# A change to a kernel

A Trainium2 kernel in raw Bass. Each change is traced through the code before it is run; then its result is given, and at the end why.

## The inputs

From the reference program:

~~~python
kernel_name = 'mk_flamingo_gated_d1_seqx_r8_644ce1'
~~~

The reference program's inputs, by name, type and shape:

~~~text
x: float32 [32, 64, 128]
ctx_1024: float32 [32, 64, 128]
itok_BxS2_0_99: int32 [32, 64]
g_xattn: float32 [1]
g_ffn: float32 [1]
L0_xattn_Wq: float32 [128, 128]
L0_xattn_Wk: float32 [128, 128]
L0_xattn_Wv: float32 [128, 128]
L0_xattn_Wo: float32 [128, 128]
L0_xattn_bo: float32 [128]
L0_ffn_router_weight: float32 [16, 128]
L0_ffn_router_bias: float32 [16]
L0_ffn_w_gate: float32 [16, 64, 128]
L0_ffn_w_up: float32 [16, 64, 128]
L0_ffn_w_down: float32 [16, 128, 64]
~~~

## The kernel

This version passes the check below. Parts that the changes do not touch are left out, as marked.

~~~python
from contextlib import ExitStack
import numpy as np
import concourse.bass as bass
from concourse import mybir
F32 = mybir.dt.float32
F32R = mybir.dt.float32r
BF16 = mybir.dt.bfloat16
I32 = mybir.dt.int32
ALU = mybir.AluOpType
ACT = mybir.ActivationFunctionType
AX = mybir.AxisListType
P = 128
B, S, D = 32, 64, 128
H, HD = 16, 8
E, I = 16, 64
NT = B * S // P
HH = H // 2
HP = H // 2
EP = E // 2
GT = 4
NG = NT // GT
NU = NT // 2
UN = 2 * P
ROUTE_STEPS = 39
LOOP_FROM, LOOP_TO = 3, NU - 2
GN = GT * P
NEG = -1000000000.0
NPIECE = 3
X_CHUNKS = [(0, 2), (2, 4), (4, 6), (6, 10), (10, NT)]
TOKEN_CHUNKS = [(0, 2), (2, 6), (6, NT)]
LN_EPS = 1e-5
SM_SCALE = float(1.0 / np.sqrt(HD))
GROUPS, PER_GROUP, TOP_K = 4, 4, 4
LAG = 3
RING = LAG + 1
FILL = 6
ROUTED_SCALE = 2.5
def neg_pieces():
    rest, out = np.float32(NEG), []
    for _ in range(NPIECE):
        piece = (rest.reshape(1).view(np.uint32) & np.uint32(0xFFFF0000)).view(np.float32)[0]
        out.append(piece)
        rest = np.float32(rest - piece)
    assert rest == 0
    return out
# ... lines 46 to 57 left out
    before = np.broadcast_to((j < g).astype(np.float32), (P, GROUPS, GROUPS))
    after = np.broadcast_to((j > g).astype(np.float32), (P, GROUPS, GROUPS))
# ... lines 60 to 62 left out
def build(nc, a, out):
    ctx = ExitStack()
    with ctx:
        def sb(name, shape, dt=F32):
            return ctx.enter_context(nc.sbuf_tensor(name, shape, dt))
        def sem(name):
            return ctx.enter_context(nc.semaphore(name))
        def split(buf, widths):
            ends = np.cumsum(widths).tolist()
            return [buf[:, e - w:e] for e, w in zip(ends, widths)]
        tables = sb("tables", [P, P + HH + 1 + 2 * GROUPS * GROUPS])
# ... lines 74 to 81 left out
        rows = sb("rows", [P, P + E + 2])
        bo_rows, rbias, gates = split(rows, [P, E, 2])
        tgates = sb("tgates", [P, 2])
# ... lines 85 to 97 left out
        x1_all = sb("x1_all", [P, NT, D])
# ... lines 99 to 103 left out
        keys_tok = sb("keys_tok", [P, NT, 2, S], I32)
# ... lines 105 to 155 left out
        comb_parts = sb("comb_parts", [P, GT, 2, E])
        combT = sb("combT", [P, NG * GN], F32R)
        silu_g = sb("silu_g", [P, 2, GN])
        gu = sb("gu", [P, 2, GN])
        hid = sb("hid", [P, 2, GN])
        hid_hi = sb("hid_hi", [P, RING, GN], F32R)
        hid_lo = sb("hid_lo", [P, RING, GN], F32R)
        yT = sb("yT", [P, GN])
        y_out = sb("y_out", [P, NT, D])
        ps = [ctx.enter_context(nc.psum_tensor(f"ps_scores{i}", [P, 2, 512], F32)) for i in range(2)]
        ps_pT = [ctx.enter_context(nc.psum_tensor(f"ps_pT{i}", [P, 4, P], F32)) for i in range(2)]
        ps_front = ctx.enter_context(nc.psum_tensor("ps_front", [P, 512], F32))
        ps_back = ctx.enter_context(nc.psum_tensor("ps_back", [P, 512], F32))
        f_xT, f_kT = ps_front[:, 0:UN], ps_front[:, UN:2 * UN]
        f_v, f_qT = ps_front[:, 0:UN], ps_front[:, UN:2 * UN]
        ps_gate = [ps[0][:, 0, :], ps[0][:, 1, :]]
        ps_up = [ps[1][:, 0, :], ps[1][:, 1, :]]
        ps_comb = [ps_pT[0][:, :, :].rearrange("p a b -> p (a b)"), ps_pT[1][:, :, :].rearrange("p a b -> p (a b)")]
        ps_yT, ps_turned = ps_front, ps_back
        ld_tables, ld_wk, ld_w, ld_mask, ld_mask_rest, ld_rows, ld_back = (
            sem("ld_tables"), sem("ld_wk"), sem("ld_w"), sem("ld_mask"), sem("ld_mask_rest"), sem("ld_rows"), sem("ld_back"))
        ld_moe, ld_wd = sem("ld_moe"), sem("ld_wd")
        ld_x = [sem(f"ld_x{c}") for c in range(len(X_CHUNKS))]
        ld_ctx_k, ld_ctx_v = sem("ld_ctx_k"), sem("ld_ctx_v")
        half_set, q_zeroed, v_set, combT_zeroed = sem("half_set"), sem("q_zeroed"), sem("v_set"), sem("combT_zeroed")
        chain = sem("chain")
        var1_ready, rstd1_ready = sem("var1_ready"), sem("rstd1_ready")
        keep_ready, ones_set, neg_ready, tanh_ready, gbo_ready = (
            sem("keep_ready"), sem("ones_set"), sem("neg_ready"), sem("tanh_ready"), sem("gbo_ready"))
        xh_ready, xk_done, xT_ready, kT_ready, k_exp_ready, first_k_exp = (
            sem("xh_ready"), sem("xk_done"), sem("xT_ready"), sem("kT_ready"), sem("k_exp_ready"), sem("first_k_exp"))
        qv_done, q_ready, v_ready, xbo_ready = sem("qv_done"), sem("q_ready"), sem("v_ready"), sem("xbo_ready")
        scores_done, max_ready, sub_ready, probs_ready = (
            sem("scores_done"), sem("max_ready"), sem("sub_ready"), sem("probs_ready"))
        pT_done, pT_ready = sem("pT_done"), sem("pT_ready")
        pv_done, oT_ready, o_turned, o_inv_ready, o_tok_ready = (
            sem("pv_done"), sem("oT_ready"), sem("o_turned"), sem("o_inv_ready"), sem("o_tok_ready"))
        on_turned, onT_ready, wo_done, x1_ready = sem("on_turned"), sem("onT_ready"), sem("wo_done"), sem("x1_ready")
        st2_ready, mv2_ready, var2_ready, rstd2_ready, xh2_ready = (
            sem("st2_ready"), sem("mv2_ready"), sem("var2_ready"), sem("rstd2_ready"), sem("xh2_ready"))
        x2_turned, x2T_ready, x2hi_ready, x2lo_ready, logits_done, elog_ready = (
            sem("x2_turned"), sem("x2T_ready"), sem("x2hi_ready"), sem("x2lo_ready"), sem("logits_done"), sem("elog_ready"))
        whi_ready, wlo_ready = sem("whi_ready"), sem("wlo_ready")
        parts_ready, parts_turned, combT_ready = sem("parts_ready"), sem("parts_turned"), sem("combT_ready")
        gate_done, up_done, comb_done, silu_ready, gu_ready, hid_ready, down_done = (
            sem("gate_done"), sem("up_done"), sem("comb_done"), sem("silu_ready"), sem("gu_ready"),
            sem("hid_ready"), sem("down_done"))
        hid_hi_ready, hid_lo_ready = sem("hid_hi_ready"), sem("hid_lo_ready")
        yT_ready, y_turned, y_ready, y_sent = sem("yT_ready"), sem("y_turned"), sem("y_ready"), sem("y_sent")
        route_step = sem("route_step")
        x_dram = a["x"].rearrange("b s d -> (b s) d").rearrange("(t p) d -> p t d", p=P)
        out_dram = out.rearrange("b s d -> (b s) d").rearrange("(t p) d -> p t d", p=P)
        ctx_dram = a["ctxT"]
        def v_pair(w, h2):
            return w[:, :].rearrange("p (n h d) -> p n h d", h=2, d=HD)[:, :, h2, :]
        block = ctx.enter_context(nc.Block())
        def pipeline(eng, step):
            for u in range(-1, LOOP_FROM):
                step(u)
            with eng.Fori(LOOP_FROM, LOOP_TO) as u:
                step(u)
            for u in range(LOOP_TO, NU + 3):
                step(u)
        def live(u, d):
            return not isinstance(u, int) or 0 <= u + d < NU
        def step_is(u, k):
            return isinstance(u, int) and u == k
        def past(t, k):
            return not isinstance(t, int) or t >= k
        def unit_tiles(u):
            return bass.ds(2 * u, 2)
        def tile_of(buf, u, j):
            return buf[:, bass.ds(2 * u + j, 1), :].squeeze(1)
        def flat(ap):
            return ap.rearrange("p t d -> p (t d)")
        @block.sync
        def _(sp):
            def load_x(c):
                a_, b_ = X_CHUNKS[c]
                sp.dma_start(x_all[:, a_:b_, :], x_dram[:, a_:b_, :]).then_inc(ld_x[c], 16)
            load_x(0)
            def unit_ctx(u):
                return ctx_dram[:, bass.ds(UN * u, UN)].rearrange("d (t p) -> d t p", t=2)
            def step(u):
                if live(u, 1):
                    if past(u, 0):
                        sp.wait_ge(xk_done, u + 1)
                    sp.dma_start(ctx_k[:, :, :], unit_ctx(u + 1)).then_inc(ld_ctx_k, 16)
                if step_is(u, -1):
                    sp.dma_start(tables[:, :], a["c_tables"]).then_inc(ld_tables, 16)
                    for c in range(1, len(X_CHUNKS)):
                        load_x(c)
                    sp.dma_start(w_back[:, :], a["w_back"]).then_inc(ld_back, 16)
                if live(u, 0):
                    if past(u, 1):
                        sp.wait_ge(qv_done, u + 1)
                    sp.dma_start(ctx_v[:, :, :], unit_ctx(u)).then_inc(ld_ctx_v, 16)
                if step_is(u, 0):
                    sp.dma_start(wg_f[:, :], a["wgT"]).then_inc(ld_moe, 16)
                    sp.dma_start(wu_f[:, :], a["wuT"]).then_inc(ld_moe, 16)
                    sp.dma_start(expert_rows_f[:, :, :], a["c_expert_rows"].rearrange("p (q c) -> p q c", q=EP)
                                 ).then_inc(ld_moe, 16)
                    sp.dma_start(wd_f[:, :, :], a["wdT"].rearrange("(q p) d -> p q d", p=P)).then_inc(ld_wd, 16)
            pipeline(sp, step)
            with sp.Fori(0, NG) as g:
                sp.wait_ge(y_ready, g + 1)
                sp.dma_start(out_dram[:, bass.ds(GT * g, GT), :], y_out[:, bass.ds(GT * g, GT), :]).then_inc(y_sent, 16)
            sp.wait_ge(y_sent, 16 * NG)
        @block.scalar
        def _(act):
            act.dma_start(wk[:, :], a["wk"]).then_inc(ld_wk, 16)
            act.dma_start(w_qv[:, :], a["w_qv"]).then_inc(ld_w, 16)
            keys_flat = keys_tok[:, :, :, :].rearrange("p t b k -> p (t b k)")
            act.dma_start(keys_flat[:, 0:UN], a["itok"][0:1, 0:UN].partition_broadcast(P)).then_inc(ld_mask, 16)
            act.dma_start(keys_flat[:, UN:B * S], a["itok"][0:1, UN:B * S].partition_broadcast(P)).then_inc(ld_mask_rest, 16)
            act.dma_start(rows[:, :], a["rows"].partition_broadcast(P)).then_inc(ld_rows, 16)
            def exp_half(u, j, h):
                n = 4 * u + 2 * j + h + 1
                act.wait_ge(sub_ready, n)
                if past(u, 1):
                    act.wait_ge(pT_done, n - 4)
                nc.scalar.activation(probs[:, j, 512 * h:512 * h + 512],
                                     flat(s_sub[:, j, HH * h:HH * h + HH, :]),
                                     ACT.Exp, scale=SM_SCALE).then_inc(probs_ready, 1)
            def probs_out(u, j, h):
                act.wait_ge(pT_done, 4 * u + 2 * j + h + 1)
                if past(u, 1):
                    act.wait_ge(pv_done, u)
                nc.scalar.copy(pT[:, j, 4 * h:4 * h + 4, :], ps_pT[h][:, :, :]).then_inc(pT_ready, 1)
            def q_out(u, j):
                if past(u, 0):
                    act.wait_ge(scores_done, 4 * u + 2 * j + 2)
                for half in range(2):
                    r = slice(64 * half, 64 * half + 64)
                    nc.scalar.copy(q_blk[r, j, :, 64 * half:64 * half + 64],
                                   f_qT[r, P * j:P * j + P].rearrange("p (b q) -> p b q", b=2)).then_inc(q_ready, 1)
            def step(u):
# ... lines 293 to 312 left out
                if live(u, 1):
                    act.wait_ge(xk_done, u + 2)
                    if past(u, 0):
                        act.wait_ge(qv_done, u + 1)
                    nc.scalar.copy(xT[:, :], f_xT).then_inc(xT_ready, 1)
                    if step_is(u, 0):
                        act.wait_ge(ld_moe, 16 * 3)
                        nc.scalar.copy(wg_hi[:, :], wg_f[:, :]).then_inc(whi_ready, 1)
                        nc.scalar.copy(expert_rows[:, :, :], expert_rows_f[:, :, :]).then_inc(whi_ready, 1)
                if live(u, -1):
                    act.wait_ge(pv_done, u)
                    nc.scalar.copy(flat(oT[:, :, :]), ps_back[:, :]).then_inc(oT_ready, 1)
                if step_is(u, NU):
                    act.wait_ge(combT_zeroed, 1)
                    weights_out(0, ps_front)
                    silu(0, 2)
                if live(u, 1):
# ... lines 330 to 333 left out
                    if step_is(u, 0):
                        nc.scalar.copy(wu_hi[:, :], wu_f[:, :]).then_inc(whi_ready, 1)
                    if step_is(u, 1):
                        act.wait_ge(ld_wd, 16)
                        nc.scalar.copy(wd_hi[:, :, :], wd_f[:, :, :]).then_inc(whi_ready, 1)
                if live(u, -1):
                    act.wait_ge(on_turned, u)
                    nc.scalar.copy(flat(onT[:, :, :]), ps_back[:, 0:UN]).then_inc(onT_ready, 1)
                if step_is(u, NU):
                    hid_high(0, 0)
# ... lines 344 to 359 left out
                if live(u, -2):
                    act.wait_ge(x2_turned, u - 1)
                    if live(u, -3):
                        act.wait_ge(logits_done, u - 2)
                        act.wait_ge(x2lo_ready, u - 2)
                    nc.scalar.copy(x2T[:, :], ps_back[:, 0:UN]).then_inc(x2T_ready, 1)
                    act.wait_ge(x2T_ready, u - 1)
                    nc.scalar.copy(x2_hi[:, bass.ds(UN * (u - 2), UN)], x2T[:, :]).then_inc(x2hi_ready, 1)
                if step_is(u, NU):
                    hid_high(0, 1)
                if step_is(u, NU + 1):
                    hid_high(0, 3)
                if step_is(u, -1):
                    act.wait_ge(ld_rows, 16)
                    nc.scalar.activation(tgates[:, :], gates[:, :], ACT.Tanh).then_inc(tanh_ready, 1)
            def weights_out(g, bank):
                act.wait_ge(parts_turned, g + 1)
                nc.scalar.copy(combT[0:2 * E, bass.ds(GN * g, GN)], bank[0:2 * E, :]).then_inc(combT_ready, 1)
            def silu(g, q):
                n = EP * g + q
                act.wait_ge(gate_done, n + 1)
                if past(n, 2):
                    act.wait_ge(gu_ready, n - 1)
                nc.scalar.activation(silu_g[:, q % 2, :], ps_gate[q % 2], ACT.Silu).then_inc(silu_ready, 1)
            def hid_high(g, q):
                n = EP * g + q
                act.wait_ge(hid_ready, n + 1)
                if past(n, RING):
                    act.wait_ge(down_done, n - RING + 1)
                nc.scalar.copy(hid_hi[:, q % RING, :], hid[:, q % 2, :]).then_inc(hid_hi_ready, 1)
            def yT_out(g):
                act.wait_ge(down_done, EP * (g + 1))
                if past(g, 1):
                    act.wait_ge(y_turned, g)
                nc.scalar.copy(yT[:, :], ps_yT[:, :]).then_inc(yT_ready, 1)
            pipeline(act, step)
            for q in range(FILL, EP - 1):
                silu(0, q)
                hid_high(0, q - 1)
            late_logits = exp_logit[:, NT - GT:NT, :]
            act.wait_ge(elog_ready, NU)
            nc.scalar.activation(late_logits, late_logits, ACT.Exp, scale=-1.0).then_inc(elog_ready, 1)
            silu(0, EP - 1)
            hid_high(0, EP - 2)
            def group(g):
                for q in range(EP):
                    if q == LAG:
                        yT_out(g - 1)
                    silu(g, q)
                    if q == 0:
                        weights_out(g, ps_turned)
                        hid_high(g - 1, EP - 1)
                    else:
                        hid_high(g, q - 1)
            group(1)
            with act.Fori(2, NG) as g:
                group(g)
            hid_high(NG - 1, EP - 1)
            yT_out(NG - 1)
        @block.gpsimd
        def _(pool):
            nc.gpsimd.memset(minus_half[:, :], -0.5).then_inc(half_set, 1)
            nc.gpsimd.memset(ones[:, :], 1.0).then_inc(ones_set, 1)
            nc.gpsimd.memset(v_blk[:, :, :, :], 0.0).then_inc(v_set, 1)
            pool.wait_ge(v_set, 1)
            nc.gpsimd.memset(v_blk[0:64, :, :, 16:17], 1.0).then_inc(v_set, 1)
            nc.gpsimd.memset(v_blk[64:128, :, :, 17:18], 1.0).then_inc(v_set, 1)
            pool.wait_ge(v_set, 3)
            nc.gpsimd.memset(q_blk[:, :, :, :], 0.0).then_inc(q_zeroed, 1)
            pool.wait_ge(half_set, 1)
            def rstd1_of(c):
                pool.wait_ge(var1_ready, c + 1)
                k = slice(*X_CHUNKS[c])
                nc.gpsimd.tensor_tensor(rstd1[:, k], var1[:, k], minus_half[:, k], ALU.pow).then_inc(rstd1_ready, 1)
            def weights_lo(k):
                pool.wait_ge(whi_ready, (1, 3, 4)[k // 2])
                w = slice(512 * (k % 2), 512 * (k % 2) + 512)
                f, hi, lo = ((wg_f[:, w], wg_hi[:, w], wg_lo[:, w]), (wu_f[:, w], wu_hi[:, w], wu_lo[:, w]),
                             (flat(wd_f[:, :, :])[:, w], flat(wd_hi[:, :, :])[:, w], flat(wd_lo[:, :, :])[:, w]))[k // 2]
                nc.gpsimd.tensor_tensor(lo, f, hi.bitcast(F32), ALU.subtract).then_inc(wlo_ready, 1)
            def hid_low(g, q):
                n = EP * g + q
                pool.wait_ge(hid_hi_ready, n + 1)
                if past(n, RING):
                    pool.wait_ge(down_done, n - RING + 1)
                nc.gpsimd.tensor_tensor(hid_lo[:, q % RING, :], hid[:, q % 2, :], hid_hi[:, q % RING, :].bitcast(F32),
                                        ALU.subtract).then_inc(hid_lo_ready, 1)
            def expand(u, j):
                if past(u, 0):
                    pool.wait_ge(scores_done, 4 * u + 2 * j + 2)
                nc.gpsimd.tensor_tensor(k_exp[:, j, :, :, :],
                                        kT[:, j, :, :].unsqueeze(2).broadcast_to([P, 2, HH, S]),
                                        head_mask[:, :].unsqueeze(1).unsqueeze(3).broadcast_to([P, 2, HH, S]),
                                        ALU.mult).then_inc(k_exp_ready, 2 if step_is(u, -1) else 1)
            def step(u):
                if live(u, -2):
                    pool.wait_ge(var2_ready, u - 1)
                    nc.gpsimd.tensor_tensor(rstd2[:, :], var2[:, :], minus_half[:, 0:2], ALU.pow).then_inc(rstd2_ready, 1)
                if step_is(u, 0):
                    rstd1_of(2)
                if step_is(u, 1) or step_is(u, 2):
                    weights_lo(2 * u - 2)
                if step_is(u, NU - 2):
                    weights_lo(4)
                if step_is(u, NU):
                    hid_low(0, 0)
                if step_is(u, NU + 1):
                    hid_low(0, 1)
                    hid_low(0, 2)
                if step_is(u, NU + 2):
                    hid_low(0, 4)
                if live(u, 1):
                    pool.wait_ge(kT_ready, u + 2)
                    if not step_is(u, -1):
                        expand(u, 0)
                if step_is(u, 1) or step_is(u, 2):
                    rstd1_of(u + 2)
                if step_is(u, 0):
                    pool.wait_ge(gbo_ready, 1)
                if live(u, 0):
                    tiles = unit_tiles(u)
                    nc.gpsimd.tensor_tensor(x1_all[:, tiles, :], x_all[:, tiles, :],
                                            gbo[:, :].unsqueeze(1).broadcast_to([P, 2, D]), ALU.add).then_inc(xbo_ready, 1)
                if live(u, 1):
                    expand(u, 1)
                if step_is(u, -1):
                    rstd1_of(1)
                if step_is(u, 1) or step_is(u, 2):
                    weights_lo(2 * u - 1)
                if step_is(u, NU - 2):
                    weights_lo(5)
                if live(u, -2):
                    pool.wait_ge(x2hi_ready, u - 1)
                    cols = bass.ds(UN * (u - 2), UN)
                    nc.gpsimd.tensor_tensor(x2_lo[:, cols], x2T[:, :], x2_hi[:, cols].bitcast(F32),
                                            ALU.subtract).then_inc(x2lo_ready, 1)
                if step_is(u, NU + 1):
                    hid_low(0, 3)
            rstd1_of(0)
            nc.gpsimd.memset(combT[:, :].bitcast(F32), 0.0).then_inc(combT_zeroed, 1)
            pool.wait_ge(ld_tables, 16)
            pipeline(pool, step)
            for q in range(FILL - 1, EP):
                hid_low(0, q)
            with pool.Fori(1, NG) as g:
                for q in range(EP):
                    hid_low(g, q)
        @block.vector
        def _(dve):
            links = [0]
            def link(instruction):
                links[0] += 1
                instruction.then_inc(chain, 1)
                dve.wait_ge(chain, links[0])
            def stats1(c):
                dve.wait_ge(ld_x[c], 16)
                for t in range(*X_CHUNKS[c]):
                    last = nc.vector.bn_stats(stats[:, t, :], x_all[:, t, :])
                link(last)
                for t in range(*X_CHUNKS[c]):
                    last = nc.vector.bn_aggr(mv1[:, t, :], stats[:, t, :])
                link(last)
                k = slice(*X_CHUNKS[c])
                nc.vector.tensor_scalar(var1[:, k], mv1[:, k, 1], LN_EPS, None, ALU.add).then_inc(var1_ready, 1)
            stats1(0)
            def find_kept(c):
                t = slice(*TOKEN_CHUNKS[c])
                nc.vector.tensor_scalar(keep[:, t, :, :], keys_tok[:, t, :, :], 0.0, None, ALU.not_equal
                                        ).then_inc(keep_ready, 1)
            def find_padding(c):
                t = slice(*TOKEN_CHUNKS[c])
                nc.vector.tensor_scalar(neg_rows[:, t, :, :], keys_tok[:, t, :, :], 0.0, neg_col[:, :],
                                        ALU.is_equal, ALU.mult).then_inc(neg_ready, 1)
            def scores_max(u, j, h):
                dve.wait_ge(scores_done, 4 * u + 2 * j + h + 1)
                nc.vector.tensor_reduce(s_max[:, j, HH * h:HH * h + HH],
                                        ps[j][:, h, :].rearrange("p (h k) -> p h k", k=S),
                                        AX.X, ALU.max).then_inc(max_ready, 1)
            def scores_sub(u, j, h):
                n = 4 * u + 2 * j + h + 1
                dve.wait_ge(max_ready, n)
                if past(u, 1):
                    dve.wait_ge(probs_ready, n - 4)
                nc.vector.tensor_tensor(s_sub[:, j, HH * h:HH * h + HH, :],
                                        ps[j][:, h, :].rearrange("p (h k) -> p h k", k=S),
                                        s_max[:, j, HH * h:HH * h + HH].unsqueeze(2).broadcast_to([P, HH, S]),
                                        ALU.subtract).then_inc(sub_ready, 1)
            def route(g):
                n = [0]
                def done(instruction):
                    n[0] += 1
                    instruction.then_inc(route_step, 1)
                def then():
                    dve.wait_ge(route_step, ROUTE_STEPS * g + n[0])
                tiles = bass.ds(GT * g, GT)
                dve.wait_ge(elog_ready, 2 * g + 2 if isinstance(g, int) else NU + 1)
                if past(g, 1):
                    dve.wait_ge(parts_turned, g)
# ... lines 558 to 655 left out
                nc.vector.tensor_tensor(comb_parts[:, :, 1, :], comb[:, :, :], comb_hi[:, :, :].bitcast(F32),
                                        ALU.subtract).then_inc(parts_ready, 1)
                assert n[0] == ROUTE_STEPS, n[0]
            def finish(g):
                dve.wait_ge(y_turned, g + 1)
                tiles = bass.ds(GT * g, GT)
                nc.vector.scalar_tensor_tensor(out=flat(y_out[:, tiles, :]), in0=ps_turned[:, :], scalar=tgates[:, 1:2],
                                               in1=flat(x1_all[:, tiles, :]), op0=ALU.mult, op1=ALU.add
                                               ).then_inc(y_ready, 1)
            def routing(steps, k):
                for _ in range(k):
                    next(steps, None)
            def silu_times_up(g, q):
                n = EP * g + q
                dve.wait_ge(silu_ready, n + 1)
                dve.wait_ge(up_done, n + 1)
                if past(n, 2):
                    dve.wait_ge(hid_ready, n - 1)
                nc.vector.tensor_tensor(gu[:, q % 2, :], silu_g[:, q % 2, :], ps_up[q % 2], ALU.mult).then_inc(gu_ready, 1)
            def weighted(g, q):
                n = EP * g + q
                dve.wait_ge(gu_ready, n + 1)
                dve.wait_ge(comb_done, n + 1)
                if past(n, 2):
                    dve.wait_ge(hid_lo_ready, n - 1)
                nc.vector.tensor_tensor(hid[:, q % 2, :], gu[:, q % 2, :], ps_comb[q % 2], ALU.mult).then_inc(hid_ready, 1)
            def pair(g, q):
                silu_times_up(g, q)
                weighted(g, q)
            route0, route1 = route(0), route(1)
            def step(u):
# ... lines 687 to 706 left out
                if live(u, -2):
                    for j in range(2):
                        last = nc.vector.bn_aggr(mv2[:, j, :], stats2[:, j, :])
                    last.then_inc(mv2_ready, 1)
                    dve.wait_ge(mv2_ready, u - 1)
                    nc.vector.tensor_scalar(var2[:, :], mv2[:, :, 1], LN_EPS, None, ALU.add).then_inc(var2_ready, 1)
                if step_is(u, NU - 2) or step_is(u, NU - 1):
                    routing(route0, 2)
                if step_is(u, NU):
                    routing(route0, ROUTE_STEPS)
                    silu_times_up(0, 0)
                    routing(route1, 5)
                if step_is(u, NU + 1):
                    pair(0, 2)
                    routing(route1, 3)
                if live(u, 0):
                    scores_max(u, 0, 1)
                    scores_sub(u, 0, 1)
                if step_is(u, NU - 2) or step_is(u, NU - 1):
                    routing(route0, 1)
                if step_is(u, 1) or step_is(u, 2):
                    stats1(u + 2)
                if step_is(u, 0):
                    find_padding(2)
                    dve.wait_ge(tanh_ready, 1)
                    nc.vector.tensor_scalar(gbo[:, :], bo_rows[:, :], tgates[:, 0:1], None, ALU.mult).then_inc(gbo_ready, 1)
                if step_is(u, -1):
                    dve.wait_ge(ld_mask, 16)
                    dve.wait_ge(ld_tables, 16)
                    find_kept(0)
                    find_padding(0)
                if live(u, 1):
# ... lines 739 to 743 left out
                    nc.vector.tensor_tensor(kT[:, :, :, :].rearrange("p t b k -> p (t b) k"),
                                            f_kT.rearrange("p (a k) -> p a k", k=S),
                                            keep[:, unit_tiles(u + 1), :, :].rearrange("p t b k -> p (t b) k"),
                                            ALU.mult).then_inc(kT_ready, 1)
                if step_is(u, -1):
                    dve.wait_ge(kT_ready, 1)
                    nc.vector.tensor_tensor(k_exp[:, 0, :, :, :],
                                            kT[:, 0, :, :].unsqueeze(2).broadcast_to([P, 2, HH, S]),
                                            head_mask[:, :].unsqueeze(1).unsqueeze(3).broadcast_to([P, 2, HH, S]),
                                            ALU.mult).then_inc(first_k_exp, 1)
                    stats1(1)
                    dve.wait_ge(ld_mask_rest, 16)
                    find_kept(1)
                    find_padding(1)
                if live(u, -2):
# ... lines 759 to 761 left out
                    for j in range(2):
                        last = nc.vector.tensor_scalar(xh2[:, j, :], tile_of(x1_all, u - 2, j), mv2[:, j, 0:1],
                                                       rstd2[:, j:j + 1], ALU.subtract, ALU.mult)
                    last.then_inc(xh2_ready, 1)
                if live(u, 0):
                    scores_max(u, 1, 0)
                if live(u, -1):
                    dve.wait_ge(o_turned, u)
                    o_ps = ps_back[:, :].rearrange("p (n c) -> p n c", c=32)
                    nc.vector.reciprocal(o_inv[:, :, :], o_ps[:, :, 16:18]).then_inc(o_inv_ready, 1)
                    dve.wait_ge(o_inv_ready, u)
                    nc.vector.tensor_tensor(o_tok[:, :, :, :],
                                            o_ps[:, :, 0:16].rearrange("p n (h d) -> p n h d", h=2),
                                            o_inv[:, :, :].unsqueeze(3).broadcast_to([P, 2 * HP, 2, HD]),
                                            ALU.mult).then_inc(o_tok_ready, 1)
                if step_is(u, NU):
                    silu_times_up(0, 1)
                    weighted(0, 0)
                    weighted(0, 1)
                    routing(route1, 3)
                if step_is(u, NU + 1):
                    pair(0, 3)
                    routing(route1, 3)
                if step_is(u, NU + 2):
                    pair(0, 4)
                    routing(route1, 3)
                if live(u, 0):
                    scores_sub(u, 1, 0)
                if live(u, 0):
                    if live(u, 1):
                        dve.wait_ge(q_ready, 4 * u + 6)
                    else:
                        dve.wait_ge(qv_done, u + 2)
                    if past(u, 1):
                        dve.wait_ge(pv_done, u)
                    else:
                        dve.wait_ge(v_set, 3)
                    for h2 in range(2):
                        r = slice(64 * h2, 64 * h2 + 64)
                        nc.vector.tensor_copy(v_blk[r, :, :, HD * h2:HD * h2 + HD],
                                              f_v[r, :].rearrange("p (b n d) -> p b n d", n=HP, d=HD)).then_inc(v_ready, 1)
                    scores_max(u, 1, 1)
                if live(u, -1):
                    dve.wait_ge(wo_done, u)
                    dve.wait_ge(xbo_ready, u)
                    tiles = flat(x1_all[:, unit_tiles(u - 1), :])
                    nc.vector.scalar_tensor_tensor(out=tiles, in0=ps_back[:, UN:2 * UN], scalar=tgates[:, 0:1],
                                                   in1=tiles, op0=ALU.mult, op1=ALU.add).then_inc(x1_ready, 1)
                    dve.wait_ge(x1_ready, u)
                if live(u, 0):
                    scores_sub(u, 1, 1)
                if step_is(u, NU + 2):
                    pair(0, 5)
                    routing(route1, 3)
                if live(u, -1):
                    for j in range(2):
                        last = nc.vector.bn_stats(stats2[:, j, :], tile_of(x1_all, u - 1, j))
                    last.then_inc(st2_ready, 1)
                if step_is(u, LOOP_FROM - 1):
                    dve.wait_ge(rstd1_ready, len(X_CHUNKS))
                if step_is(u, NU - 2) or step_is(u, NU - 1):
                    routing(route0, 4)
                if step_is(u, NU):
                    routing(route1, 3)
            pipeline(dve, step)
            def group(g, last):
                following = iter(()) if last else route(g + 1)
                for q in range(EP):
                    routing(following, 1)
                    silu_times_up(g, q)
                    routing(following, 1)
                    weighted(g, q)
                    routing(following, 3)
                    if q == LAG:
                        finish(g - 1)
                routing(following, ROUTE_STEPS)
            for q in range(FILL, EP):
                pair(0, q)
                routing(route1, 5)
            routing(route1, ROUTE_STEPS)
            with dve.Fori(1, NG - 1) as g:
                group(g, False)
            group(NG - 1, True)
            finish(NG - 1)
        @block.tensor
        def _(pe):
            def turn(dst, src):
                return nc.tensor.transpose(dst, src, ident[:, :])
            def scores(u, j, h):
                n = 4 * u + 2 * j + h + 1
                pe.wait_ge(q_ready, 4 * u + 2 * j + 2)
                if not step_is(u, 0) or j == 1:
                    pe.wait_ge(k_exp_ready, 2 * u + j + 1)
                if past(u, 1):
                    pe.wait_ge(sub_ready, n - 4)
                else:
                    pe.wait_ge(first_k_exp, 1)
                    pe.wait_ge(ones_set, 1)
# ... lines 860 to 866 left out
            def turn_probs(u, j, h):
                n = 4 * u + 2 * j + h + 1
                pe.wait_ge(probs_ready, n)
                if not isinstance(n, int) or n > 2:
                    pe.wait_ge(pT_ready, n - 2)
                for k in range(4):
                    c = 4 * h + k
                    last = turn(ps_pT[h][:, k, :], probs[:, j, P * c:P * c + P])
                last.then_inc(pT_done, 1)
            def turn_weights(g, bank):
                pe.wait_ge(parts_ready, 2 * g + 2)
                if past(g, 1):
                    pe.wait_ge(combT_ready, g)
                for k in range(GT):
                    last = nc.tensor.transpose(bank[0:2 * E, P * k:P * k + P],
                                               comb_parts[:, k, :, :].rearrange("p a e -> p (a e)"), ident[:, :])
                last.then_inc(parts_turned, 1)
            def product3(dst, w_hi, w_lo, c, tok, done):
                w = slice(P * c, P * c + P)
                nc.tensor.matmul(dst, w_lo[:, w], x2_hi[:, tok], start=True, stop=False)
                nc.tensor.matmul(dst, w_hi[:, w], x2_lo[:, tok], start=False, stop=False)
                nc.tensor.matmul(dst, w_hi[:, w], x2_hi[:, tok], start=False, stop=True).then_inc(done, 1)
            def gate(g, q):
                n = EP * g + q
                tok = bass.ds(GN * g, GN)
                if past(n, 2):
                    pe.wait_ge(silu_ready, n - 1)
                product3(ps_gate[q % 2], wg_hi, wg_lo, q, tok, gate_done)
            def up(g, q):
                n = EP * g + q
                tok = bass.ds(GN * g, GN)
                if past(n, 2):
                    pe.wait_ge(gu_ready, n - 1)
                product3(ps_up[q % 2], wu_hi, wu_lo, q, tok, up_done)
            def gate_up(g, q):
                gate(g, q)
                up(g, q)
            def weights(g, q):
                n = EP * g + q
                pe.wait_ge(combT_ready, g + 1)
                if past(n, 2):
                    pe.wait_ge(hid_ready, n - 1)
                nc.tensor.matmul(ps_comb[q % 2], expert_rows[:, q, :], combT[:, bass.ds(GN * g, GN)], start=True, stop=True
                                 ).then_inc(comb_done, 1)
            def down(g, q):
                n = EP * g + q
                pe.wait_ge(hid_hi_ready, n + 1)
                if q == 0 and past(g, 1):
                    pe.wait_ge(yT_ready, g)
                first, last = q == 0, q == EP - 1
                nc.tensor.matmul(ps_yT[:, :], wd_lo[:, q, :], hid_hi[:, q % RING, :], start=first, stop=False)
                nc.tensor.matmul(ps_yT[:, :], wd_hi[:, q, :], hid_hi[:, q % RING, :], start=False, stop=False)
                pe.wait_ge(hid_lo_ready, n + 1)
                nc.tensor.matmul(ps_yT[:, :], wd_hi[:, q, :], hid_lo[:, q % RING, :], start=False, stop=last
                                 ).then_inc(down_done, 1)
            def turn_y(g):
                pe.wait_ge(yT_ready, g + 1)
                for k in range(GT):
                    last = turn(ps_turned[:, P * k:P * k + P], yT[:, P * k:P * k + P])
                last.then_inc(y_turned, 1)
            def logits(u):
                pe.wait_ge(x2T_ready, u - 2)
                for j in range(2):
                    last = nc.tensor.matmul(ps_back[:, UN + E * j:UN + E * j + E], x2T[:, P * j:P * j + P], rwT[:, :],
                                            start=True, stop=True)
                last.then_inc(logits_done, 1)
            def front(u):
# ... lines 934 to 939 left out
                if step_is(u, -1):
                    pe.wait_ge(ld_tables, 16)
                pe.wait_ge(xh_ready, u + 2)
                for j in range(2):
# ... lines 944 to 961 left out
            def turn_output(u):
                pe.wait_ge(oT_ready, u)
                for k in range(4):
                    last = turn(ps_back[:, P * k:P * k + P], oT[:, k, :])
                last.then_inc(o_turned, 1)
# ... lines 967 to 987 left out
            def turn_normalised(u):
                pe.wait_ge(o_tok_ready, u)
                for j in range(2):
                    last = turn(ps_back[:, P * j:P * j + P],
                                o_tok[:, HP * j:HP * j + HP, :, :].rearrange("p n h d -> p (n h d)"))
                last.then_inc(on_turned, 1)
            def project_output(u):
                pe.wait_ge(onT_ready, u)
                if step_is(u, 1):
                    pe.wait_ge(ld_back, 16)
                for j in range(2):
                    last = nc.tensor.matmul(ps_back[:, UN + P * j:UN + P * j + P], onT[:, j, :], wo[:, :],
                                            start=True, stop=True)
                last.then_inc(wo_done, 1)
            def turn_x2(u):
                pe.wait_ge(xh2_ready, u - 1)
                if live(u, -1):
                    pe.wait_ge(x1_ready, u)
                else:
                    pe.wait_ge(elog_ready, u - 2)
                for j in range(2):
                    last = turn(ps_back[:, P * j:P * j + P], xh2[:, j, :])
                last.then_inc(x2_turned, 1)
# ... lines 1011 to 1051 left out
            def second_drain(u):
                down(0, 0)
                gate_up(0, 4)
                logits(u)
                weights(0, 4)
                down(0, 1)
                turn_x2(u)
            def third_drain(u):
                gate_up(0, 5)
                logits(u)
                weights(0, 5)
                down(0, 2)
            def step(u):
                if isinstance(u, int) and u >= NU - 1:
                    (last_attention, first_drain, second_drain, third_drain)[u - NU + 1](u)
                    return
                if live(u, 0):
                    scores(u, 0, 0)
                if live(u, -1):
                    turn_probs(u - 1, 1, 0)
                if live(u, -3):
                    logits(u)
                if live(u, 0):
                    scores(u, 0, 1)
                if live(u, -1):
                    turn_probs(u - 1, 1, 1)
                front(u)
                if live(u, -1):
                    values(u)
                if live(u, 0):
                    scores(u, 1, 0)
                if live(u, -1):
                    turn_output(u)
                v_and_q(u)
                if live(u, -1):
                    turn_normalised(u)
                if live(u, 0):
                    scores(u, 1, 1)
                if live(u, -1):
                    project_output(u)
                if live(u, 0):
                    turn_probs(u, 0, 0)
                    turn_probs(u, 0, 1)
                if live(u, -2):
                    turn_x2(u)
            pe.wait_ge(ld_wk, 16)
            pipeline(pe, step)
            for q in range(FILL, EP):
                gate_up(0, q)
                weights(0, q)
                down(0, q - LAG)
            pe.wait_ge(elog_ready, NU)
            pe.wait_ge(x2lo_ready, NU)
            with pe.Fori(1, NG) as g:
                for q in range(EP):
                    gate_up(g, q)
                    if q == 0:
                        turn_weights(g, ps_turned)
                    if q == LAG:
                        turn_y(g - 1)
                    down(*((g, q - LAG) if q >= LAG else (g - 1, EP + q - LAG)))
                    weights(g, q)
            for q in range(EP - LAG, EP):
                down(NG - 1, q)
            turn_y(NG - 1)
def kernel(**inputs):
    import concourse.bacc as _bacc
    from concourse.bass_utils import run_bass_kernel_spmd as _run
    f = {k: np.asarray(v) for k, v in inputs.items()}
    arrays = {
        "x": f["x"],
        "ctxT": f["ctx_1024"].reshape(B * S, D).T,
        "itok": f["itok_BxS2_0_99"].reshape(1, B * S),
        "wk": f["L0_xattn_Wk"],
        "w_qv": np.concatenate([f["L0_xattn_Wq"], f["L0_xattn_Wv"]], 1),
        "w_back": np.concatenate([f["L0_xattn_Wo"], f["L0_ffn_router_weight"].T], 1),
        "rows": np.concatenate([f["L0_xattn_bo"], f["L0_ffn_router_bias"], f["g_xattn"], f["g_ffn"]]),
        "wgT": f["L0_ffn_w_gate"].reshape(E * I, D).T,
        "wuT": f["L0_ffn_w_up"].reshape(E * I, D).T,
        "wdT": f["L0_ffn_w_down"].transpose(0, 2, 1).reshape(E * I, D),
    }
    arrays.update(constants())
    arrays = {k: np.ascontiguousarray(v) for k, v in arrays.items()}
    nc = _bacc.Bacc("TRN2", target_bir_lowering=False, num_devices=1)
    aps = {k: nc.dram_tensor(f"in_{k}", v.shape, mybir.dt.from_np(v.dtype), kind="ExternalInput").ap()
           for k, v in arrays.items()}
    out = nc.dram_tensor("out_x", (B, S, D), F32, kind="ExternalOutput").ap()
    build(nc, aps, out)
    r = _run(nc, [{f"in_{k}": v for k, v in arrays.items()}], core_ids=[0])
    return r.results[0]["out_x"]
~~~

## The check

Each version is built for the chip and then run in the instruction-level simulator with its race detector on. The run must end, and the outputs must be finite and agree with the reference within bounds. A version can fail by a data race, a semaphore race, a deadlock, NaN or inf, wrong values, a read of memory that it has not written, or a refusal by the build. The simulator fills memory that was never written with NaN and refuses most reads of bytes that still belong to an earlier tile.

## Change 1, to the kernel above

~~~diff
--- before.py
+++ after.py
@@ -172,6 +172,7 @@
         ps_up = [ps[1][:, 0, :], ps[1][:, 1, :]]
         ps_comb = [ps_pT[0][:, :, :].rearrange("p a b -> p (a b)"), ps_pT[1][:, :, :].rearrange("p a b -> p (a b)")]
         ps_yT, ps_turned = ps_front, ps_back
+        ps_last = [ps_back[:, :], ps_comb[0]]
         ld_tables, ld_wk, ld_w, ld_mask, ld_mask_rest, ld_rows, ld_back = (
             sem("ld_tables"), sem("ld_wk"), sem("ld_w"), sem("ld_mask"), sem("ld_mask_rest"), sem("ld_rows"), sem("ld_back"))
         ld_moe, ld_wd = sem("ld_moe"), sem("ld_wd")
@@ -200,7 +201,7 @@
         gate_done, up_done, comb_done, silu_ready, gu_ready, hid_ready, down_done = (
             sem("gate_done"), sem("up_done"), sem("comb_done"), sem("silu_ready"), sem("gu_ready"),
             sem("hid_ready"), sem("down_done"))
-        hid_hi_ready, hid_lo_ready = sem("hid_hi_ready"), sem("hid_lo_ready")
+        hid_hi_ready, hid_lo_ready, last_lo_ready = sem("hid_hi_ready"), sem("hid_lo_ready"), sem("last_lo_ready")
         yT_ready, y_turned, y_ready, y_sent = sem("yT_ready"), sem("y_turned"), sem("y_ready"), sem("y_sent")
         route_step = sem("route_step")
         x_dram = a["x"].rearrange("b s d -> (b s) d").rearrange("(t p) d -> p t d", p=P)
@@ -228,6 +229,7 @@
             return buf[:, bass.ds(2 * u + j, 1), :].squeeze(1)
         def flat(ap):
             return ap.rearrange("p t d -> p (t d)")
+        keys_flat = keys_tok[:, :, :, :].rearrange("p t b k -> p (t b k)")
         @block.sync
         def _(sp):
             def load_x(c):
@@ -243,6 +245,9 @@
                     sp.dma_start(ctx_k[:, :, :], unit_ctx(u + 1)).then_inc(ld_ctx_k, 16)
                 if step_is(u, -1):
                     sp.dma_start(tables[:, :], a["c_tables"]).then_inc(ld_tables, 16)
+                    sp.dma_start(rows[:, :], a["rows"].partition_broadcast(P)).then_inc(ld_rows, 16)
+                    sp.dma_start(keys_flat[:, UN:B * S], a["itok"][0:1, UN:B * S].partition_broadcast(P)
+                                 ).then_inc(ld_mask_rest, 16)
                     for c in range(1, len(X_CHUNKS)):
                         load_x(c)
                     sp.dma_start(w_back[:, :], a["w_back"]).then_inc(ld_back, 16)
@@ -257,18 +262,19 @@
                                  ).then_inc(ld_moe, 16)
                     sp.dma_start(wd_f[:, :, :], a["wdT"].rearrange("(q p) d -> p q d", p=P)).then_inc(ld_wd, 16)
             pipeline(sp, step)
-            with sp.Fori(0, NG) as g:
+            with sp.Fori(0, NG - 1) as g:
                 sp.wait_ge(y_ready, g + 1)
                 sp.dma_start(out_dram[:, bass.ds(GT * g, GT), :], y_out[:, bass.ds(GT * g, GT), :]).then_inc(y_sent, 16)
-            sp.wait_ge(y_sent, 16 * NG)
+            for h in range(2):
+                sp.wait_ge(y_ready, NG + h)
+                t = slice(NT - GT + 2 * h, NT - GT + 2 * h + 2)
+                sp.dma_start(out_dram[:, t, :], y_out[:, t, :]).then_inc(y_sent, 16)
+            sp.wait_ge(y_sent, 16 * (NG + 1))
         @block.scalar
         def _(act):
             act.dma_start(wk[:, :], a["wk"]).then_inc(ld_wk, 16)
+            act.dma_start(keys_flat[:, 0:UN], a["itok"][0:1, 0:UN].partition_broadcast(P)).then_inc(ld_mask, 16)
             act.dma_start(w_qv[:, :], a["w_qv"]).then_inc(ld_w, 16)
-            keys_flat = keys_tok[:, :, :, :].rearrange("p t b k -> p (t b k)")
-            act.dma_start(keys_flat[:, 0:UN], a["itok"][0:1, 0:UN].partition_broadcast(P)).then_inc(ld_mask, 16)
-            act.dma_start(keys_flat[:, UN:B * S], a["itok"][0:1, UN:B * S].partition_broadcast(P)).then_inc(ld_mask_rest, 16)
-            act.dma_start(rows[:, :], a["rows"].partition_broadcast(P)).then_inc(ld_rows, 16)
             def exp_half(u, j, h):
                 n = 4 * u + 2 * j + h + 1
                 act.wait_ge(sub_ready, n)
@@ -393,12 +399,11 @@
                     act.wait_ge(y_turned, g)
                 nc.scalar.copy(yT[:, :], ps_yT[:, :]).then_inc(yT_ready, 1)
             pipeline(act, step)
-            for q in range(FILL, EP - 1):
-                silu(0, q)
-                hid_high(0, q - 1)
+            silu(0, FILL)
             late_logits = exp_logit[:, NT - GT:NT, :]
             act.wait_ge(elog_ready, NU)
             nc.scalar.activation(late_logits, late_logits, ACT.Exp, scale=-1.0).then_inc(elog_ready, 1)
+            hid_high(0, FILL - 1)
             silu(0, EP - 1)
             hid_high(0, EP - 2)
             def group(g):
@@ -415,7 +420,11 @@
             with act.Fori(2, NG) as g:
                 group(g)
             hid_high(NG - 1, EP - 1)
-            yT_out(NG - 1)
+            act.wait_ge(down_done, EP * NG)
+            act.wait_ge(y_turned, NG - 1)
+            for h in range(2):
+                c = slice(UN * h, UN * h + UN)
+                nc.scalar.copy(yT[:, c], ps_yT[:, c]).then_inc(yT_ready, 1)
         @block.gpsimd
         def _(pool):
             nc.gpsimd.memset(minus_half[:, :], -0.5).then_inc(half_set, 1)
@@ -501,9 +510,11 @@
             pipeline(pool, step)
             for q in range(FILL - 1, EP):
                 hid_low(0, q)
-            with pool.Fori(1, NG) as g:
+            with pool.Fori(1, NG - 1) as g:
                 for q in range(EP):
                     hid_low(g, q)
+            for q in range(EP - 1):
+                hid_low(NG - 1, q)
         @block.vector
         def _(dve):
             links = [0]
@@ -718,7 +729,7 @@
                     routing(route1, 5)
                 if step_is(u, NU + 1):
                     pair(0, 2)
-                    routing(route1, 3)
+                    routing(route1, 4)
                 if live(u, 0):
                     scores_max(u, 0, 1)
                     scores_sub(u, 0, 1)
@@ -778,13 +789,12 @@
                     silu_times_up(0, 1)
                     weighted(0, 0)
                     weighted(0, 1)
-                    routing(route1, 3)
                 if step_is(u, NU + 1):
                     pair(0, 3)
-                    routing(route1, 3)
+                    routing(route1, 4)
                 if step_is(u, NU + 2):
                     pair(0, 4)
-                    routing(route1, 3)
+                    routing(route1, 4)
                 if live(u, 0):
                     scores_sub(u, 1, 0)
                 if live(u, 0):
@@ -812,7 +822,7 @@
                     scores_sub(u, 1, 1)
                 if step_is(u, NU + 2):
                     pair(0, 5)
-                    routing(route1, 3)
+                    routing(route1, 4)
                 if live(u, -1):
                     for j in range(2):
                         last = nc.vector.bn_stats(stats2[:, j, :], tile_of(x1_all, u - 1, j))
@@ -822,7 +832,7 @@
                 if step_is(u, NU - 2) or step_is(u, NU - 1):
                     routing(route0, 4)
                 if step_is(u, NU):
-                    routing(route1, 3)
+                    routing(route1, 4)
             pipeline(dve, step)
             def group(g, last):
                 following = iter(()) if last else route(g + 1)
@@ -837,12 +847,22 @@
                 routing(following, ROUTE_STEPS)
             for q in range(FILL, EP):
                 pair(0, q)
-                routing(route1, 5)
+                routing(route1, 6)
             routing(route1, ROUTE_STEPS)
             with dve.Fori(1, NG - 1) as g:
                 group(g, False)
             group(NG - 1, True)
-            finish(NG - 1)
+            dve.wait_ge(hid_hi_ready, EP * NG)
+            dve.wait_ge(down_done, EP * NG - RING)
+            q = EP - 1
+            nc.vector.tensor_tensor(hid_lo[:, q % RING, :], hid[:, q % 2, :], hid_hi[:, q % RING, :].bitcast(F32),
+                                    ALU.subtract).then_inc(last_lo_ready, 1)
+            for h in range(2):
+                dve.wait_ge(y_turned, NG + h)
+                t = slice(NT - GT + 2 * h, NT - GT + 2 * h + 2)
+                nc.vector.scalar_tensor_tensor(out=flat(y_out[:, t, :]), in0=ps_last[h][:, 0:UN],
+                                               scalar=tgates[:, 1:2], in1=flat(x1_all[:, t, :]),
+                                               op0=ALU.mult, op1=ALU.add).then_inc(y_ready, 1)
         @block.tensor
         def _(pe):
             def turn(dst, src):
@@ -916,7 +936,10 @@
                 first, last = q == 0, q == EP - 1
                 nc.tensor.matmul(ps_yT[:, :], wd_lo[:, q, :], hid_hi[:, q % RING, :], start=first, stop=False)
                 nc.tensor.matmul(ps_yT[:, :], wd_hi[:, q, :], hid_hi[:, q % RING, :], start=False, stop=False)
-                pe.wait_ge(hid_lo_ready, n + 1)
+                if isinstance(n, int) and n == EP * NG - 1:
+                    pe.wait_ge(last_lo_ready, 1)
+                else:
+                    pe.wait_ge(hid_lo_ready, n + 1)
                 nc.tensor.matmul(ps_yT[:, :], wd_hi[:, q, :], hid_lo[:, q % RING, :], start=False, stop=last
                                  ).then_inc(down_done, 1)
             def turn_y(g):
@@ -1113,7 +1136,11 @@
                     weights(g, q)
             for q in range(EP - LAG, EP):
                 down(NG - 1, q)
-            turn_y(NG - 1)
+            for h in range(2):
+                pe.wait_ge(yT_ready, NG + h)
+                for k in range(2):
+                    last = turn(ps_last[h][:, P * k:P * k + P], yT[:, UN * h + P * k:UN * h + P * k + P])
+                last.then_inc(y_turned, 1)
 def kernel(**inputs):
     import concourse.bacc as _bacc
     from concourse.bass_utils import run_bass_kernel_spmd as _run
~~~

### Trace

1. The diff, in order.
- `ps_last` names `ps_back` and `ps_comb[0]` (the bank of `ps_pT[0]`).
- One new semaphore, `last_lo_ready`.
- `keys_flat` moves to the outer scope. The `rows` and `keys_flat[:, UN:]` loads move from the ACT queue to the SP queue; `w_qv` now follows the first mask load.
- SP stores three groups in a loop, then two half groups.
- ACT delays `hid_high(0, 5)` past the late exponential, and the final `yT` copy becomes two halves.
- Pool drops its last `hid_low`; DVE takes it over.
- DVE's `routing(route1, k)` counts change.
- DVE's last `finish` becomes two halves.
- PE's last `down` waits on the new semaphore; its last `turn_y` is split over two banks.

2. Constants: NT = 32·64/128 = 16, NU = 8, NG = 4, EP = 8, RING = 4, UN = 256, GN = 512.

3. Loads. Does any reader depend on the queue rather than the semaphore? `find_kept(0)` covers tiles 0–1, which are 256 keys, behind `ld_mask` 16. `find_kept(1)` follows `dve.wait_ge(ld_mask_rest, 16)`. The Tanh follows `act.wait_ge(ld_rows, 16)`, and `gbo` waits `tanh_ready`. Each semaphore still gets one DMA of 16. In SP's step -1 the preceding `ctx_k` load has no wait because `past(-1, 0)` is false, so nothing blocks the moved loads. The wait for `ld_w` is not printed, but it goes by semaphore and that DMA is still issued. The closures that use it see the outer `keys_flat`, defined before the block bodies. Closed.

4. ACT order at the end of group 0. It is now `silu(0, 6)`, wait `elog_ready` 8, exp, `hid_high(0, 5)`, `silu(0, 7)`, `hid_high(0, 6)`. Can `elog_ready` 8 need `hid_hi_ready` 6? The last logits are in `third_drain`, ahead of `weights(0, 5)` and `down(0, 2)`. Before them PE needs `gate_up(0, 5)`: `silu_ready` 4 and `gu_ready` 4. DVE's step NU+2 reaches `pair(0, 5)`, which waits `hid_lo_ready` 4, that is `hid_low(0, 3)`, fed by `hid_high(0, 3)` in ACT's step NU+1. Nothing printed there asks for slice 5. The producer of `elog_ready` is left out. The printed demand for slice 5 comes later: `pair(0, 7)` waits `hid_lo_ready` 6, and PE's `down(0, 5)` is in the group loop. No cycle shows in the printed lines.

5. Routing counts. Before: 5+3+3, 3+3, 3+3, then 5+5 = 33, then exhaustion. After: 5+4, 4+4, 4+4, then 6+6 = 37, then `routing(route1, ROUTE_STEPS)` exhausts. `next(steps, None)` tolerates overrun. The `route_step` numbers come from `n[0]` inside the generator, so the interleave does not alter them. Route 0 is exhausted before route 1 starts, as before. The body of `route` is left out; its printed entry waits are `elog_ready` 4 and `parts_turned` 1, and its start point is the unchanged `routing(route1, 5)`. Closed as far as printed.

6. Pool's count. Group 0 gives 8; `Fori(1, 3)` gives 16, so 24; the last loop over q = 0..6 gives 31. Who waits for 32? `weighted(3, 7)` waits n-1 = 30. PE's `down(3, 5)` and `down(3, 6)` wait 30 and 31; `down(3, 7)` has integer n = 31 = EP·NG-1 and takes `last_lo_ready`. In the PE register loop at g = 3 the largest is `down(3, 4)`, n = 28. No unmet wait.

7. The moved subtraction. It writes `hid_lo` slot 7 % 4 = 3 and reads `hid` slot 1 and `hid_hi` slot 3.
- The slot's earlier reader is `down(3, 3)`, whose increment makes `down_done` 28; the wait is `EP * NG - RING` = 28. The old Pool write at n = 27 fed that same matmul, so write after write is also ordered.
- The Trainium skill's VectorE page warns that program order does not make a same-engine read after write safe. `hid` slot 1 was written by DVE's `weighted(3, 7)`. Here `hid_hi_ready` 32 comes from ACT after it waited `hid_ready` 32, so the write is complete.
- All operands are SBUF, full 128 partitions, starting in one quadrant.
- Could PE hang? Its wait sits between the second and third matmul; DVE needs only `down_done` 28, which PE has already issued. ACT's `hid_high(3, 7)` also needs just 28. Closed.

8. ACT's final halves. They wait `down_done` 32 and `y_turned` 3. `turn_y(0..2)` gives 3, so the old `yT` contents have been read. `yT_ready` was 3 from `yT_out(0..2)`, and becomes 4 and 5. PE waits 4, then 5. The second ACT copy writes columns 256–511 while PE reads 0–255: disjoint SBUF bytes.

9. PSUM banks in the tail. PE must not write a bank being read by ACT or DVE.
- h = 0: PE writes `ps_back` while ACT reads `ps_front`: different banks. The previous reader of `ps_back` is `finish(2)`, issued after `weighted(3, 3)` and before `weighted(3, 4)`. DVE is strict FIFO; `hid_ready` 32 comes after it, and through `hid_hi_ready` 32, `down_done` 32 and `yT_ready` 4 reaches PE.
- h = 1: PE writes `ps_comb[0]` while DVE reads `ps_back`: different banks again. This is the hazard that a single bank would meet, since the PSUM page makes same-bank access by two engines an error. The last reader of `ps_comb[0]` is `weighted(3, 6)`, `hid_ready` 31, which ACT waited in `hid_high(3, 6)` and passed to PE. The last `weights(3, 7)` writes bank 1 of the pair.
- The bank's shape is 4·128 fp32 = 2 KiB, so columns 0–255 fit. Nothing accumulates there afterwards.

10. The halves' addresses. h = 0: tiles 12–13, `yT` columns 0–255, output columns 0–255. h = 1: tiles 14–15, `yT` columns 256 and 384, destination columns 0 and 128, read as `ps_last[1][:, 0:UN]`. They match token order. DVE waits `y_turned` 4 and 5. The operation has one PSUM tensor input and one SBUF input, which VectorE permits.

11. Stores. `y_ready` reaches 3 from `finish(0..2)`, then 4 and 5. SP's loop waits 1–3, then 4 and 5. There are 3 + 2 = 5 DMAs, 80 in total, equal to `16 * (NG + 1)`. The intermediate values are never used as a wait, so shared counting on `y_sent` does no harm.

12. Forecast. Every changed count balances, and no printed line forms a cycle. The riskiest new access is DVE writing `hid_lo` slot 3 in place of Pool; `dve.wait_ge(down_done, EP * NG - RING)` and the `hid_hi_ready` wait close it. Next is the PE write to `ps_comb[0]`, closed through `hid_ready`. The remaining doubt lies in omitted lines around `elog_ready` and `route`. The version should pass.

Verdict before the run: it passes the check (chance of passing: 91 in 100).

### Result

The version passed the check.

## Why change 1 passed

A near version failed with a data race:

~~~text
PsumBankConflict: PSUM bank conflict (core 0): DVE READ(ps_back) and the earlier PE WRITE(ps_back) both use PSUM bank 7, partitions 0-31, and nothing orders them: the earlier instruction is PE instruction #992 and engine DVE is only synchronized with PE instructions through #990.
Prior Instruction I-2992 :  PE Matmult out=[dt.float32@ps_back_set+384:[[512, 128], [1, 128]]] in=[dt.float32@tables_set:[[169, 128], [1, 128]], dt.float32@yT_set+384:[[512, 128], [1, 128]]] start_tensor_calc=True stop_tensor_calc=True is_transpose=True tile_size=(128, 128) tile_position=(0, 0)  update:S[y_turned]++1
[cut]
~~~

From that version to this one:

~~~diff
--- before.py
+++ after.py
@@ -173,4 +173,5 @@
         ps_comb = [ps_pT[0][:, :, :].rearrange("p a b -> p (a b)"), ps_pT[1][:, :, :].rearrange("p a b -> p (a b)")]
         ps_yT, ps_turned = ps_front, ps_back
+        ps_last = [ps_back[:, :], ps_comb[0]]
         ld_tables, ld_wk, ld_w, ld_mask, ld_mask_rest, ld_rows, ld_back = (
             sem("ld_tables"), sem("ld_wk"), sem("ld_w"), sem("ld_mask"), sem("ld_mask_rest"), sem("ld_rows"), sem("ld_back"))
@@ -236,5 +237,4 @@
                 sp.dma_start(x_all[:, a_:b_, :], x_dram[:, a_:b_, :]).then_inc(ld_x[c], 16)
             load_x(0)
-            sp.dma_start(tables[:, :], a["c_tables"]).then_inc(ld_tables, 16)
             def unit_ctx(u):
                 return ctx_dram[:, bass.ds(UN * u, UN)].rearrange("d (t p) -> d t p", t=2)
@@ -245,4 +245,5 @@
                     sp.dma_start(ctx_k[:, :, :], unit_ctx(u + 1)).then_inc(ld_ctx_k, 16)
                 if step_is(u, -1):
+                    sp.dma_start(tables[:, :], a["c_tables"]).then_inc(ld_tables, 16)
                     sp.dma_start(rows[:, :], a["rows"].partition_broadcast(P)).then_inc(ld_rows, 16)
                     sp.dma_start(keys_flat[:, UN:B * S], a["itok"][0:1, UN:B * S].partition_broadcast(P)
@@ -860,5 +861,5 @@
                 dve.wait_ge(y_turned, NG + h)
                 t = slice(NT - GT + 2 * h, NT - GT + 2 * h + 2)
-                nc.vector.scalar_tensor_tensor(out=flat(y_out[:, t, :]), in0=ps_turned[:, UN * h:UN * h + UN],
+                nc.vector.scalar_tensor_tensor(out=flat(y_out[:, t, :]), in0=ps_last[h][:, 0:UN],
                                                scalar=tgates[:, 1:2], in1=flat(x1_all[:, t, :]),
                                                op0=ALU.mult, op1=ALU.add).then_inc(y_ready, 1)
@@ -1138,6 +1139,6 @@
             for h in range(2):
                 pe.wait_ge(yT_ready, NG + h)
-                for k in (2 * h, 2 * h + 1):
-                    last = turn(ps_turned[:, P * k:P * k + P], yT[:, P * k:P * k + P])
+                for k in range(2):
+                    last = turn(ps_last[h][:, P * k:P * k + P], yT[:, UN * h + P * k:UN * h + P * k + P])
                 last.then_inc(y_turned, 1)
 def kernel(**inputs):
~~~

The change splits the last turn into halves so that DVE can finish one while PE turns the next. After PE's first `last.then_inc(y_turned, 1)`, DVE passes `dve.wait_ge(y_turned, NG + h)` at 4 and reads. PE waits only `yT_ready` 5, which comes from ACT, so nothing makes PE's second half wait for that read.

In the near version both halves lay in `ps_turned`, that is `ps_back`. Its message shows PE instruction #992, a transpose to `ps_back_set+384` that increments `y_turned`, and a DVE read while DVE is synchronized with PE only through #990. Column 384 is k = 3, the end of the second half; the h = 1 read waits for that very increment, so the read is the h = 0 `scalar_tensor_tensor`. Disjoint columns do not help: the Trainium skill's PSUM page makes the unit bank × quadrant, and the message names bank 7, partitions 0-31.

`ps_last = [ps_back[:, :], ps_comb[0]]` removes the clash. PE's second half goes to another bank, and `in0=ps_last[h][:, 0:UN]` reads it there. `ps_comb[0]` is free: its last reader, `weighted(3, 6)`, gives `hid_ready` 31, which ACT awaits in `hid_high(3, 6)` before PE's last `down`. No wait orders PE's second half after DVE's first read; the separate banks make such a wait unnecessary.

The trace in hindsight. The forecast was right, and step 9 decided it: it names the second-half write beside DVE's `ps_back` read as "the hazard that a single bank would meet", which is the near version's message. Step 12 ranks the `hid_lo` write above it, but printed waits close that write, and the second bank closes this hazard.

The recounts agree: 33 and 37 routing steps, 31 Pool increments against a largest wait of 31, `down_done` 28, and five stores giving 80.

Steps 4 and 5 rested on left-out lines, the producer of `elog_ready` and the body of `route`; the pass settles both doubts for the simulator. A chip run of either version: not run.

To carry over. When a PSUM hand-off is split into halves so that a reader starts while TensorE writes on, check that the halves lie in different banks or different quadrants, or that a wait orders the next write after the read. Then check who last read the newly borrowed bank.
